# A change to a kernel

A Trainium2 kernel in raw Bass. Each change is traced through the code before it is run; then its result is given, and at the end why.

## The inputs

From the reference program:

~~~python
kernel_name = 'mk_xattn_seq_d2_seqx_r2_eb1a96'
~~~

The reference program's inputs, by name, type and shape:

~~~text
x: float32 [4, 1024, 1024]
ctx_2048: float32 [4, 64, 1024]
mask_Bx1xSxS2_ff0: float32 [4, 1, 1024, 64]
mask_BxS2_bf1: bool [4, 64]
L0_xattn_Wq: float32 [1024, 1024]
L0_xattn_bq: float32 [1024]
L0_xattn_Wk: float32 [1024, 256]
L0_xattn_bk: float32 [256]
L0_xattn_Wv: float32 [1024, 256]
L0_xattn_bv: float32 [256]
L0_xattn_Wo: float32 [1024, 1024]
L0_xattn_bo: float32 [1024]
L0_xattn_gamma: float32 [1024]
L0_xattn_beta: float32 [1024]
L1_xattn_Wq: float32 [1024, 1024]
L1_xattn_Wk: float32 [1024, 1024]
L1_xattn_Wv: float32 [1024, 1024]
L1_xattn_Wo: float32 [1024, 1024]
L1_xattn_ln_gamma: float32 [1024]
L1_xattn_ln_beta: float32 [1024]
L1_xattn_gate: float32 [1]
~~~

## The kernel

This version passes the check below. Parts that the changes do not touch are left out, as marked.

~~~python
from contextlib import ExitStack
import concourse.bass as bass
from concourse import mybir
F32 = mybir.dt.float32
F32R = mybir.dt.float32r
U8 = mybir.dt.uint8
ALU = mybir.AluOpType
ACT = mybir.ActivationFunctionType
AX_X = mybir.AxisListType.X
P = 128
BATCH, SEQ, D = 4, 1024, 1024
KEYS = 64
TOKENS = BATCH * SEQ
KT = D // P
BLK = 512
NBLK = TOKENS // BLK
TPB = BLK // P
NTILE = TOKENS // P
HALF = 512
H0, KVH0 = 32, 8
HD0 = D // H0
GRP = H0 // KVH0
# ... lines 23 to 28 left out
CTX = BATCH * KEYS
def f32(ap):
    return ap.bitcast(F32)
def three(nc, out, a, b, start, stop):
    nc.tensor.matmul(out, a[1], b[0], start=start, stop=False)
    nc.tensor.matmul(out, a[0], b[1], start=False, stop=False)
    return nc.tensor.matmul(out, a[0], b[0], start=False, stop=stop)
def row(ap, n):
    return ap.rearrange("(o n) -> o n", o=1).to_broadcast([P, n])
BASE = 17 * 1024
UNITS = NBLK * KT
SLOTS = 2 * NTILE
CHUNK = 256
NCHUNK = TOKENS // CHUNK
TAB, LEAD = 6, 4
def stored_in(u):
    v = u - 4 if u < UNITS + 2 else u - 5
    return [v] if 0 <= v < UNITS and u != UNITS + 2 else []
def after(eng, sem, n):
    if n > 0:
        eng.wait_ge(sem, n)
def program(nc, ps, ident, d, w):
    with ExitStack() as mem:
        def at(name, kb, shape, dt=F32):
            return nc.alloc_sbuf_tensor_at(name, shape, dt, offset=BASE + int(kb * 1024))
        def sem(name):
            return mem.enter_context(nc.semaphore("a_" + name))
        def sems(name, n):
            return [sem(f"{name}{i}") for i in range(n)]
# ... lines 58 to 64 left out
        wkr, wvr = at("wk0r", 168, [P, KT, KV0]), at("wv0r", 152, [P, KT, KV0])
        wk = [at("wk0h", 176, [P, KT, KV0], F32R), at("wk0l", 168, [P, KT, KV0], F32R)]
        wv = [at("wv0h", 184, [P, KT, KV0], F32R), at("wv0l", 152, [P, KT, KV0], F32R)]
        kst = [at(f"kst{h}", 136 + 2 * h, [P, BATCH, 2, KEYS], F32R) for h in range(2)]
        vst = [at(f"vst{r}", 140 + 2 * r, [P, KVH0, 2, HD0], F32R) for r in range(2)]
        kf, vf = at("kf", 202, [P, 2, CTX]), at("vf", 204, [P, 2, KV0])
        qs = [[at(f"qs{i}{x}", 152 + 4 * i + 2 * j, [P, TPB, P], F32R) for j, x in enumerate("hl")] for i in range(2)]
        kb = [at(f"kb{i}", 160 + 2 * i, [P, GRP, 2, KEYS], F32R) for i in range(2)]
        vb = [at(f"vb{i}", 164 + 2 * i, [P, 2, 2, P], F32R) for i in range(2)]
        pr = [at(f"pr{i}", 168 + 4 * i, [P, GRP, TPB, KEYS]) for i in range(2)]
        pTr = [at(f"pT{i}r", 176 + 8 * i, [P, 2, GRP, P]) for i in range(2)]
        pT = [[at(f"pT{i}h", 180 + 8 * i, [P, 2, GRP, P], F32R), at(f"pT{i}l", 176 + 8 * i, [P, 2, GRP, P], F32R)]
              for i in range(2)]
        ot = [at(f"ot{i}", 202 + 2 * i, [P, BLK]) for i in range(2)]
        mask = [at(f"mask{i}", 192 + i, [P, TPB, KEYS]) for i in range(2)]
        wor = at("wo0r", 64, [P, KT, D])
        wo = [at("wo0h", 0, [P, KT, D], F32R), at("wo0l", 64, [P, KT, D], F32R)]
        oc = [at(f"ocr{i}", o + 8, [P, KT, CHUNK]) for i, o in enumerate((128, 96))]
        oT = [[at(f"oc{i}h", o, [P, KT, CHUNK], F32R), at(f"oc{i}l", o + 8, [P, KT, CHUNK], F32R)]
              for i, o in enumerate((128, 96))]
# ... lines 85 to 99 left out
        def pieces(name, places):
            hi = [at(f"{name}{c}h", o, [P, 2, HALF], F32R) for c, o in enumerate(places)]
            lo = [at(f"{name}{c}l", o + 4, [P, 2, HALF], F32R) for c, o in enumerate(places)]
            return [hi, lo]
        A0 = (56, 112, 120, 152, 196, 160, 168, 180)
        A, B = pieces("A", A0), pieces("B", (0, 8, 16, 24, 64, 48, 40, 32))
# ... lines 106 to 116 left out
        def part(start, n):
            return small[:, start:start + n]
        bq, bk, bv_row, brow = part(0, KT), part(8, 2), at("bv", 128, [P, KV0]), at("brow", 129, [KT + 2, P])
# ... lines 120 to 124 left out
        rstd, nbias = part(118, 1), part(119, 1)
        gam1, bet1 = part(120, KT), part(128, KT)
        mx1, sm1, rs1, gate, gt = part(144, H1), part(160, H1), part(176, H1), part(192, 1), part(193, 1)
        Q = [ps[:, HALF * i:HALF * (i + 1)] for i in range(2)]
        S, TR = [ps[:, 1024:2048], ps[:, 2048:3072]], ps[:, 2048:3072]
        V = [ps[:, 3072 + HALF * i:][:, :HALF] for i in range(2)]
        C2 = ps[:, 0:2048]
        O, TT = Q, S[0]
        PJ = [TR[:, HALF * i:][:, :CTX] for i in range(2)]
        X = [V] + [[t[:, HALF * i:HALF * (i + 1)] for i in range(2)] for t in (TT, TR)]
        S1, O1 = [ps[:, 1024:2048], ps[:, 2048:3072]], V
        (ctx_ld, kv_ld0, kv_ld1, b_ld, bv_ld, b_turned, b_done, ones, ctx_t, ctx_hi, ctx_lo, kv_hi, kv_lo, k_done, v_done, kfull, k_hi, k_lo,
         vfull, v_hi, v_lo, kv_st, vv_st, wq_hi, wq_lo, x_turned, x_hi, x_lo, q_done, q_hi, q_lo, zeroed, mask_ld, scores,
         s_read, maxed, centered, exped, summed, recips, probs, p_turned, p_hi, p_lo, pv, o_ev) = (sem(n) for n in (
             "ctx_ld kv_ld0 kv_ld1 b_ld bv_ld b_turned b_done ones ctx_t ctx_hi ctx_lo kv_hi kv_lo k_done v_done kfull k_hi k_lo vfull v_hi "
             "v_lo kv_st vv_st wq_hi wq_lo x_turned x_hi x_lo q_done q_hi q_lo zeroed mask_ld scores s_read maxed centered "
             "exped summed recips probs p_turned p_hi p_lo pv o_ev").split())
        w_ld, x_ld, k_ld, v_ld, o_st = sems("w_ld", 4), sems("x_ld", 4), sems("k_ld", 2), sems("v_ld", 2), sems("o_st", 2)
        (wo_hi, wo_lo, c_ld, oc_hi, oc_lo, o_done, xbo, y_done, st_done, aggr, coef, applied, scaled, normed,
         wt_turned, wT_hi, wT_lo, w1_hi, w1_lo, wo1_turned, wo1_hi, wo1_lo, proj, bd_hi, bd_lo, outer, evac_a,
         evac_d) = (sem(n) for n in (
             "wo_hi wo_lo c_ld oc_hi oc_lo o_done xbo y_done st_done aggr coef applied scaled normed "
             "wt_turned wT_hi wT_lo w1_hi w1_lo wo1_turned wo1_hi wo1_lo proj bd_hi bd_lo outer evac_a evac_d").split())
# ... lines 148 to 166 left out
        def wq_early(u):
            return (2, 3) if u == 0 else ()
        def wq_late(u):
            return (4, 5) if u == 0 else (6,) if u == 3 else (7,) if u == 5 else ()
        def half(i):
            return slice(KT // 2 * i, KT // 2 * (i + 1))
        def next_x(u):
            t, g = divmod(u, KT)
            return 4 * (t + 1) + g // 2 if g % 2 == 0 and t + 1 < NBLK else None
        def wo_groups(u):
            return (u - (UNITS - 7),) if UNITS - 7 <= u < UNITS else ()
        def chunk0(u):
            i, r = divmod(u - 2 * KT - 14, 4)
            return i if 0 <= i < 4 and r == 0 else None
        def pairs(s):
            return range(3 * (s - 3), min(3 * (s - 2), 8))
        def place(f, r, i):
            pair, tile = 8 * f + r, 2 * ((8 * f + r) % 3) + i
            return ost_st[tile], 16 * (pair // 3)
        def table(h):
            return divmod(h - LEAD, TAB) if 0 <= h - LEAD < TAB * KT else (None, None)
        def load_x(eng, n):
            for a in range(4):
                eng.dma_start(xr[n % 4][32 * a:32 * (a + 1)], d["x"][P * n:P * (n + 1), 256 * a:256 * (a + 1)]
                              .rearrange("(t j) c -> j t c", t=TPB)).then_inc(x_ld[n % 4], 16)
        def sync(sp):
            def load_wq(c):
                sp.dma_start(wqr[:, :, 256 * c:256 * (c + 1)], w["Wq0"][:, 256 * c:256 * (c + 1)]
                             .rearrange("(p k) n -> p k n", k=KT)).then_inc(w_ld[c], 16)
            def load_wo(c):
                sp.dma_start(wor[:, :, 256 * c:256 * (c + 1)], w["Wo0"][:, 256 * c:256 * (c + 1)]
                             .rearrange("(k p) n -> p k n", p=P)).then_inc(w_ld[c], 16)
            def load_ctx(dst, done, rows=d["ctx"]):
                for b in range(BATCH):
                    sp.dma_start(dst[32 * b:32 * (b + 1)], rows[KEYS * b:KEYS * (b + 1), :]
                                 .rearrange("(r p) d -> p r d", r=2)).then_inc(done, 16)
            def store_norm():
                sp.wait_ge(n_applied, 2)
                for b in range(BATCH):
                    sp.dma_start(d["norm"][KEYS * b:KEYS * (b + 1), :].rearrange("(r p) d -> p r d", r=2),
                                 ctxe[32 * b:32 * (b + 1)]).then_inc(n_st, 16)
            def load_mask(t):
                sp.dma_start(mask[t % 2][:], d["mask"][BLK * t:BLK * (t + 1), :].rearrange("(p m) s -> p m s", m=TPB))\
                    .then_inc(mask_ld, 16)
# ... lines 211 to 234 left out
            def load_k(u):
                t, g = divmod(u, KT)
                for j in range(GRP):
                    sp.dma_start(f32(kb[u % 2][32 * j:32 * (j + 1), j]).rearrange("p x s -> p (x s)"),
                                 d["kv"][g // 4, t // 2, :, g % 4, :P]).then_inc(k_ld[u % 2], 16)
            def load_v(u):
                t, g = divmod(u, KT)
                for a in range(4):
                    sp.dma_start(f32(vb[u % 2][32 * a:32 * (a + 1), :, :, 32 * a:32 * (a + 1)]).rearrange("p c x d -> p (c x) d"),
                                 d["kv"][g // 4, t // 2, :, g % 4, P:].rearrange("p (q d) -> p q d", d=HD0))\
                        .then_inc(v_ld[u % 2], 16)
            def load_norm():
                for dst, name in ((gam1, "gamma1"), (bet1, "beta1")):
                    sp.dma_start(dst, w[name].rearrange("(p k) -> p k", k=KT)).then_inc(n_ld, 16)
            sp.wait_ge(zeroed, 4)
# ... lines 250 to 253 left out
            store_v()
            sp.wait_ge(vv_st, 16 * 4)
            load_v(0)
            load_v(1)
            def load_chunk(c):
                t, a = divmod(c, BLK // CHUNK)
                for i in range(2):
                    sp.wait_ge(o_st[i], 64 * 4 * (t + 1))
                after(sp, o_done, 4 * (c - 1))
                sp.dma_start(oc[c % 2][:], d["o"][t, :, :, CHUNK * a:CHUNK * (a + 1)].rearrange("g p c -> p g c"))\
                    .then_inc(oc_ld[c % 2], 16)
            def load_res(n):
                after(sp, y_done, 2 * (n - 1))
                sp.dma_start(xb[n % 2][:], d["x"][P * n:P * (n + 1), :]).then_inc(xb_ld[n % 2], 16)
            def load_wt(f):
                after(sp, wt_turned, 2 * f)
                for i, name in enumerate(("Wk1", "Wv1")):
                    for a in range(4):
                        sp.dma_start(wt[i][32 * a:32 * (a + 1)], w[name][P * f:P * (f + 1), 256 * a:256 * (a + 1)]
                                     .rearrange("(t j) c -> j t c", t=TPB)).then_inc(wt_ld[i], 16)
            def load_w1(f):
                if f == 0:
                    sp.wait_ge(pv, UNITS)
                    sp.wait_ge(n_turned, 2)
                after(sp, outer, 16 * (f - 1) + 8)
                sp.dma_start(wq1r[:], w["Wq1"][P * f:P * (f + 1), :]).then_inc(w1_ld[0], 16)
                sp.dma_start(wo1r[:], w["Wo1"].rearrange("(o p) c -> p o c", p=P)[:, :, P * f:P * (f + 1)])\
                    .then_inc(w1_ld[1], 16)
# ... lines 282 to 295 left out
            def store_x2(n):
                sp.wait_ge(normed, n + 1)
                sp.dma_start(d["x2"][P * n:P * (n + 1), :], y[n % 3][:]).then_inc(y_st[n % 3], 16)
            def slot(u):
                t, g = divmod(u, KT)
                if u == 64:
                    sp.wait_ge(q_done, UNITS)
                    for dst, name in ((bo0, "bo0"), (gam0, "gamma0"), (bet0, "beta0")):
                        sp.dma_start(dst[:], row(w[name], D)).then_inc(c_ld, 16)
                    load_chunk(1)
                    load_wt(0)
                if 1 <= u and u + 1 < UNITS:
                    sp.wait_ge(scores, u)
                    load_k(u + 1)
                if u < UNITS and (u == 1 or u and u % 2 == 0) and (n := 6 + u // 2) < NTILE:
                    sp.wait_ge(x_turned, n - 3)
                    load_x(sp, n)
                if 4 <= u <= UNITS + 1:
                    sp.wait_ge(pv, u - 3)
                    load_v(u - 2)
                if g == 2 and t + 1 < NBLK:
                    after(sp, s_read, 8 * t)
                    load_mask(t + 1)
                for v in stored_in(u):
                    sp.wait_ge(o_ev, v + 1)
                    for a in range(4):
                        sp.dma_start(d["o"][v // KT, v % KT].rearrange("(j p) c -> p j c", j=GRP)[:, :, P * a:P * (a + 1)],
                                     ot[v % 2][32 * a:32 * (a + 1)].rearrange("p (j c) -> p j c", j=GRP)).then_inc(o_st[v % 2], 16)
                if u == KT:
                    load_ctx(ctxe, n_ld)
                    load_norm()
                if u == 2 * KT + 9:
                    store_norm()
                if u == 2 * KT + 11:
                    sp.wait_ge(n_st, 64)
                    load_chunk(0)
                if u == UNITS - 8:
                    sp.wait_ge(q_done, UNITS - 8)
                    load_wo(0)
                if u == UNITS - 7:
                    load_wo(1)
                if u == UNITS - 4:
                    load_ctx(ctxn, n_back, d["norm"])
                if u == UNITS - 6:
                    load_wo(2)
                if u == UNITS - 5:
                    load_wo(3)
                if u == UNITS - 2:
                    load_res(0)
                    load_res(1)
# ... lines 346 to 365 left out
            def piece(src, c):
                n, q = divmod(c, 4)
                return src[256 * q:256 * (q + 1), HALF * n:HALF * (n + 1)].rearrange("(k p) n -> p k n", p=P)
            def piece_b(b, c, k):
                n, q = divmod(c, 4)
                return d["b"][b // 2].rearrange("f h (b p k) n -> (f h) b p k n", b=2, k=KT)\
                    [:, b % 2, :, 2 * q + k, HALF * n:HALF * (n + 1)]
            def turn_prob(u):
                sp.wait_ge(probs1, u + 1)
                sp.dma_start(d["p"][u % 2], prob[:].rearrange("p h s -> p (h s)")).then_inc(p1_st, 16)
            def load_pd(u):
                sp.wait_ge(p1_st, 16 * (u + 1))
                after(sp, p1_turned, u)
                for a in range(4):
                    sp.dma_start((pd if u else pd0)[32 * a:32 * (a + 1)], d["p"][u % 2, :, 256 * a:256 * (a + 1)]
                                 .rearrange("(t j) c -> j t c", t=TPB)).then_inc(pd_ld, 16)
            def load_a0(c):
                sp.dma_start(Ar[c][:], piece(d["a"][0], c)).then_inc(ab_ld[c // 2], 16)
# ... lines 384 to 391 left out
            def stored_x2(u):
                sp.wait_ge(y_st[u % 3], 16 * (u // 3 + 1))
            def load_xd(u):
                after(sp, x2_turned, u)
                stored_x2(u)
                for a in range(4):
                    sp.dma_start(xd[32 * a:32 * (a + 1)], d["x2"][P * u:P * (u + 1), 256 * a:256 * (a + 1)]
                                 .rearrange("(t j) c -> j t c", t=TPB)).then_inc(xd_ld, 16)
            def load_xt(u):
                stored_x2(u)
                sp.dma_start(xt[u % 2][:], d["x2"][P * u:P * (u + 1), :]).then_inc(x_ld[u % 4], 16)
# ... lines 403 to 460 left out
            def store_half(u, n):
                cols = slice(HALF * n, HALF * (n + 1))
                sp.wait_ge(out_done, 2 * u + n + 1)
                sp.dma_start(d["out"][P * u:P * (u + 1), cols], xt[u % 2][:, cols]).then_inc(stored[u % 4], 16)
            def store_out(u):
                sp.wait_ge(out_done, 2 * (u + 1))
                sp.dma_start(d["out"][P * u:P * (u + 1), :], xt[u % 2][:]).then_inc(stored[u % 4], 16)
# ... lines 468 to 479 left out
        def tensor(pe):
# ... lines 481 to 519 left out
            def slot(u):
                t, g = divmod(u, KT)
                def query(ks):
                    if ks[0] == 0:
                        if g == 0:
                            pe.wait_ge(x_lo, 4 * (t + 1))
                        after(pe, q_lo, u - 1)
                    for k in ks:
                        if t == 0 and k == 0:
                            pe.wait_ge(wq_lo, g + 1)
                        last = three(nc, Q[u % 2], [wq[x][:, k, P * g:P * (g + 1)] for x in (0, 1)],
                                     [xT[t % 2][x][:, k] for x in (0, 1)], k == 0, k == KT - 1)
                    if ks[-1] == KT - 1:
                        last.then_inc(q_done, 1)
                def values_of(v):
                    pe.wait_ge(p_lo, v + 1)
                    pe.wait_ge(v_ld[v % 2], 16 * 4 * (v // 2 + 1))
                    after(pe, o_ev, v - 1)
                    for c in range(2):
                        last = three(nc, V[v % 2], [vb[v % 2][:, c, x] for x in (0, 1)], [pT[v % 2][x][:, c].rearrange("p j n -> p (j n)") for x in (0, 1)],
                                     c == 0, c == 1)
                    last.then_inc(pv, 1)
                if u < UNITS:
                    query(range(0, 4))
                if 4 <= u < UNITS + 2:
                    values_of(u - 4)
                if u < UNITS:
                    query(range(4, 6))
                if 1 <= u <= UNITS:
                    v = u - 1
                    if u < UNITS:
                        pe.wait_ge(q_lo, v + 1)
                    pe.wait_ge(k_ld[v % 2], 16 * GRP * (v // 2 + 1))
                    after(pe, s_read, v - 1)
                    if v == 1:
                        pe.wait_ge(vfull, 2)
                    if u == UNITS:
                        half_tile(0, range(3))
                        pe.wait_ge(q_lo, v + 1)
                    for m in range(TPB):
                        last = three(nc, S[v % 2][:, 256 * m:256 * (m + 1)], [qs[v % 2][x][:, m] for x in (0, 1)],
                                     [kb[v % 2][:, :, x] for x in (0, 1)], True, True)
                    last.then_inc(scores, 1)
                if u < UNITS:
                    query(range(6, KT))
                else:
                    if u >= UNITS + SLOTS - 2:
                        logits(u - (UNITS + SLOTS - 2))
                    half_tile(u - UNITS, range(KT) if u > UNITS else range(3, KT))
                if 1 <= u - UNITS < 3:
                    turn_norm(u - UNITS - 1)
                if 2 <= u - UNITS < 4:
                    values_of(u - 4)
            def half_tile(h, ks):
                n, half = divmod(h, 2)
                c, a = divmod(n, 2)
                if ks[0] == 0:
                    if h % 4 == 0:
                        pe.wait_ge(oc_lo, 2 * c + 4)
                    if h < 2:
                        pe.wait_ge(wo_lo, 4 * (h + 1))
                    if h == 0:
                        pe.wait_ge(q_lo, UNITS - 1)
                    after(pe, y_done, h - 1)
                for k in ks:
                    last = three(nc, O[half], [oT[c % 2][x][:, k, P * a:P * (a + 1)] for x in (0, 1)],
                                 [wo[x][:, k, HALF * half:HALF * (half + 1)] for x in (0, 1)], k == 0, k == KT - 1)
                if ks[-1] == KT - 1:
                    last.then_inc(o_done, 1)
# ... lines 589 to 683 left out
        def scalar(act):
            def split_x(n):
                act.wait_ge(x_turned, n + 1)
                t, m = divmod(n, TPB)
                c = slice(P * m, P * (m + 1))
                nc.scalar.copy(xT[t % 2][0][:, :, c], xTr[t % 2][:, :, c]).then_inc(x_hi, 1)
            def split_wq(g):
                c = slice(P * g, P * (g + 1))
                act.wait_ge(w_ld[g // 2], 16)
                nc.scalar.copy(wq[0][:, :, c], wqr[:, :, c]).then_inc(wq_hi, 1)
            def split_wo(g):
                c = slice(P * g, P * (g + 1))
                act.wait_ge(w_ld[g // 2], 32)
                act.wait_ge(q_done, UNITS - KT + g + 1)
                nc.scalar.copy(wo[0][:, :, c], wor[:, :, c]).then_inc(wo_hi, 1)
            def norm_rows(r):
                act.wait_ge(n_coef, 5)
                nc.scalar.activation(ctxe[:, r], ctxe[:, r], ACT.Identity, scale=crstd[:, r:r + 1], bias=cnb[:, r:r + 1])\
                    .then_inc(n_applied, 1)
# ... lines 703 to 740 left out
            for r in range(2):
                act.wait_ge(vfull, r + 1)
                nc.scalar.copy(vst[r][:, :, 0, :], vf[:, r].rearrange("p (g d) -> p g d", g=KVH0)).then_inc(v_hi, 1)
            act.wait_ge(b_done, 1)
            def slot(u):
                if 2 <= u < UNITS + 2:
                    v = u - 2
                    act.wait_ge(centered, v + 1)
                    e = pr[v % 2][:].rearrange("p j m s -> p (j m s)")
                    nc.scalar.activation(e, e, ACT.Exp).then_inc(exped, 1)
                if u < UNITS:
                    for g in wq_early(u):
                        split_wq(g)
                    if (n := next_x(u)) is not None:
                        split_x(n)
                    for g in wo_groups(u):
                        split_wo(g)
                for v in stored_in(u):
                    act.wait_ge(pv, v + 1)
                    after(act, o_st[v % 2], 64 * (v // 2))
                    nc.scalar.copy(ot[v % 2][:].rearrange("p (j i m) -> p j i m", j=GRP, m=TPB),
                                   V[v % 2].rearrange("p (j m i) -> p j i m", j=GRP, m=TPB)).then_inc(o_ev, 1)
                if u < UNITS:
                    act.wait_ge(q_done, u + 1)
                    after(act, scores, u - 1)
                    nc.scalar.activation(qs[u % 2][0][:], Q[u % 2].rearrange("p (n m) -> p m n", m=TPB), ACT.Identity,
                                         bias=bq[:, u % KT:u % KT + 1]).then_inc(q_hi, 1)
                    for g in wq_late(u):
                        split_wq(g)
                    if u == UNITS - 1:
                        split_wo(KT - 1)
                    if u - 2 * KT in (6, 7):
                        norm_rows(u - 2 * KT - 6)
                if u in (UNITS + 1, UNITS + 2):
                    norm_columns(u - (UNITS + 1))
                if 2 <= u < UNITS + 2:
                    v = u - 2
                    act.wait_ge(p_turned, v + 1)
                    nc.scalar.copy(pT[v % 2][0][:], pTr[v % 2][:]).then_inc(p_hi, 1)
                if (i := chunk0(u)) is not None:
                    chunk_hi(0, i, 2)
            def chunk_hi(c, i, size=4):
                act.wait_ge(oc_ld[c % 2], 16 * (c // 2 + 1))
                after(act, o_done, 4 * (c - 1))
                nc.scalar.copy(oT[c % 2][0][:, size * i:size * (i + 1)], oc[c % 2][:, size * i:size * (i + 1)]).then_inc(oc_hi, 1)
            def affine(n):
                act.wait_ge(coef, 4 * (n + 1))
                nc.scalar.activation(y[n % 3][:], y[n % 3][:], ACT.Identity, scale=rstd, bias=nbias).then_inc(applied, 1)
            def diagonal(f, i):
                act.wait_ge(proj, 2 * f + i + 1)
                after(act, outer, 16 * (f - 1) + 8 * (i + 1))
                nc.scalar.copy(bd[i][0][:].rearrange("p b (r i) -> p b r i", r=2),
                               PJ[i].rearrange("p (r b i) -> p b r i", r=2, b=BATCH)).then_inc(bd_hi, 1)
# ... lines 794 to 797 left out
                def split_wt(f, i):
                    act.wait_ge(wt_turned, 2 * f + i + 1)
                    after(act, proj, 2 * f + i)
                    nc.scalar.copy(wT[0][:], wTr[:]).then_inc(wT_hi, 1)
# ... lines 802 to 835 left out
            def split_a0(c):
                act.wait_ge(ab_ld[c // 2], 32)
                nc.scalar.copy(A[0][c][:], Ar[c][:]).then_inc(a_hi, 1)
# ... lines 839 to 858 left out
            def split_x2(u):
                act.wait_ge(x2_turned, u + 1)
                nc.scalar.copy(x2T[0][:], x2r[:]).then_inc(x2_hi, 1)
            def exponential(u):
                act.wait_ge(centered1, u + 1)
                nc.scalar.activation(prob[:], prob[:], ACT.Exp).then_inc(exped1, 1)
            def prob_hi(u):
                act.wait_ge(p1_turned, u + 1)
                after(act, o1_done, 2 * (u - 1))
                nc.scalar.copy(probT[u % 2][0][:], probr[u % 2][:]).then_inc(p1_hi, 1)
# ... lines 869 to 916 left out
        def vector(dve):
            def turn_x(n):
                t, m = divmod(n, TPB)
                dve.wait_ge(x_ld[n % 4], 64 * (n // 4 + 1))
                after(dve, q_done, KT * (t - 1))
                nc.vector.transpose(xTr[t % 2][:, :, P * m:P * (m + 1)].rearrange("p k (t j) -> p t k j", t=TPB),
                                    xr[n % 4][:].rearrange("p t (i k) -> p t k i", k=KT)).then_inc(x_turned, 1)
# ... lines 924 to 929 left out
            def split_ctx(dst, i, n):
                dve.wait_ge(ctx_hi, n)
                nc.vector.tensor_tensor(dst[1][:, 2 * i:2 * i + 2, :], C2[:, HALF * i:HALF * (i + 1)]
                                        .rearrange("p (k c) -> p k c", k=2), f32(dst[0][:, 2 * i:2 * i + 2, :]),
                                        ALU.subtract).then_inc(ctx_lo, 1)
            def split_wq(g):
                c = slice(P * g, P * (g + 1))
                dve.wait_ge(wq_hi, g + 1)
                nc.vector.tensor_tensor(wq[1][:, :, c], wqr[:, :, c], f32(wq[0][:, :, c]), ALU.subtract).then_inc(wq_lo, 1)
            def split_wo(g):
                c = slice(P * g, P * (g + 1))
                dve.wait_ge(wo_hi, g + 1)
                nc.vector.tensor_tensor(wo[1][:, :, c], wor[:, :, c], f32(wo[0][:, :, c]), ALU.subtract).then_inc(wo_lo, 1)
            def norm_stats(i):
                r, n = divmod(i, 2)
                dve.wait_ge(n_ld, 32 + 64)
                nc.vector.bn_stats(cst[:, r, n], ctxe[:, r, HALF * n:HALF * (n + 1)]).then_inc(n_stat, 1)
# ... lines 947 to 968 left out
            for r in range(2):
                dve.wait_ge(v_hi, r + 1)
                nc.vector.tensor_tensor(vst[r][:, :, 1, :], vf[:, r].rearrange("p (g d) -> p g d", g=KVH0),
                                        f32(vst[r][:, :, 0, :]), ALU.subtract).then_inc(v_lo, 1)
            def slot(u):
                if 1 <= u <= UNITS and (n := next_x(u - 1)) is not None:
                    split_x(n)
                if 2 <= u < UNITS + 2:
                    v = u - 2
                    dve.wait_ge(exped, v + 1)
                    nc.vector.tensor_reduce(sm, pr[v % 2][:].rearrange("p j m s -> p (j m) s"), AX_X, ALU.add)\
                        .then_inc(summed, 1)
                    dve.wait_ge(summed, v + 1)
                    after(dve, probs, v)
                    nc.vector.reciprocal(rs, sm).then_inc(recips, 1)
                if u < UNITS and (n := next_x(u)) is not None:
                    turn_x(n)
                for g in wq_early(u):
                    split_wq(g)
                if u == 2 * KT + 2:
                    dve.wait_ge(n_stat, 4)
                    for r in range(2):
                        nc.vector.bn_aggr(cmv[:, r], cst[:, r]).then_inc(n_aggr, 1)
                if 1 <= u <= UNITS:
                    v = u - 1
                    t = v // KT
                    p = pr[v % 2]
                    if v % KT == 0:
                        dve.wait_ge(mask_ld, 16 * (t + 1))
                    dve.wait_ge(scores, v + 1)
                    nc.vector.tensor_tensor(p[:].rearrange("p j m s -> p m j s"),
                                            S[v % 2].rearrange("p (m j s) -> p m j s", m=TPB, j=GRP),
                                            mask[t % 2][:].unsqueeze(2).to_broadcast([P, TPB, GRP, KEYS]), ALU.add)\
                        .then_inc(s_read, 1)
                    dve.wait_ge(s_read, v + 1)
                    after(dve, centered, v)
                    nc.vector.tensor_reduce(mx, p[:].rearrange("p j m s -> p (j m) s"), AX_X, ALU.max).then_inc(maxed, 1)
                if 2 <= u < UNITS + 2:
                    v = u - 2
                    dve.wait_ge(probs, v + 1)
                    after(dve, pv, v - 1)
                    nc.vector.transpose(pTr[v % 2][:].rearrange("p b j n -> p b (j n)").rearrange("p b (h i) -> p h b i", i=32),
                                        pr[v % 2][:].rearrange("p j m (b i) -> p (j m) b i", b=2)).then_inc(p_turned, 1)
                if u < UNITS:
                    dve.wait_ge(q_hi, u + 1)
                    nc.vector.scalar_tensor_tensor(out=qs[u % 2][1][:], in0=Q[u % 2].rearrange("p (n m) -> p m n", m=TPB), scalar=bq[:, u % KT:u % KT + 1],
                                                   in1=f32(qs[u % 2][0][:]), op0=ALU.add, op1=ALU.subtract).then_inc(q_lo, 1)
                for g in wq_late(u):
                    split_wq(g)
                for g in wo_groups(u):
                    split_wo(g)
                if u == UNITS - 1:
                    split_wo(KT - 1)
                if u in range(KT + 3, KT + 11, 2):
                    norm_stats((u - KT - 3) // 2)
                if (i := chunk0(u - 1)) is not None:
                    dve.wait_ge(oc_hi, i + 1)
                    nc.vector.tensor_tensor(oT[0][1][:, 2 * i:2 * i + 2], oc[0][:, 2 * i:2 * i + 2],
                                            f32(oT[0][0][:, 2 * i:2 * i + 2]), ALU.subtract).then_inc(oc_lo, 1)
                if u == UNITS:
                    v = UNITS - 2
                    dve.wait_ge(p_hi, v + 1)
                    nc.vector.tensor_tensor(pT[v % 2][1][:], pTr[v % 2][:], f32(pT[v % 2][0][:]), ALU.subtract).then_inc(p_lo, 1)
            def gamma(n):
                dve.wait_ge(applied, n + 1)
                nc.vector.tensor_tensor(y[n % 3][:], y[n % 3][:], gam0[:], ALU.mult).then_inc(scaled, 1)
            def diagonal(f, i):
                dve.wait_ge(bd_hi, 2 * f + i + 1)
                nc.vector.tensor_tensor(bd[i][1][:].rearrange("p b (r i) -> p b r i", r=2),
                                        PJ[i].rearrange("p (r b i) -> p b r i", r=2, b=BATCH),
                                        f32(bd[i][0][:]).rearrange("p b (r i) -> p b r i", r=2), ALU.subtract).then_inc(bd_lo, 1)
            def out_slot(h):
                n, half = divmod(h, 2)
                if h == 0:
                    dve.wait_ge(c_ld, 48)
                def split_wt(f, i):
                    dve.wait_ge(wT_hi, 2 * f + i + 1)
                    nc.vector.tensor_tensor(wT[1][:], wTr[:], f32(wT[0][:]), ALU.subtract).then_inc(wT_lo, 1)
                f, s = table(h)
                if f is not None and s == 0:
                    split_wt(f, 0)
                f, s = table(h - 1)
                if f is not None:
# ... lines 1052 to 1056 left out
                    elif s == 2:
                        dve.wait_ge(wo1_hi, f + 1)
                        nc.vector.tensor_tensor(woT[1][:], TT, f32(woT[0][:]), ALU.subtract).then_inc(wo1_lo, 1)
                        diagonal(f, 1)
                if half == 0 and n:
# ... lines 1062 to 1064 left out
                if half == 0:
                    dve.wait_ge(xbo, n + 1)
                    after(dve, y_st[n % 3], 16 * (n // 3))
                nc.vector.tensor_tensor(y[n % 3][:, cols], O[half], xb[n % 2][:, cols], ALU.add).then_inc(y_done, 1)
                dve.wait_ge(y_done, h + 1)
                if half == 0:
# ... lines 1071 to 1101 left out
            def low(which, b, c):
                dve.wait_ge(b_hi if which else a_hi, B0.index(c) + 1 if which and b == 0 else KT * b + c + 1)
                M = B if which else A
                src = Ar[c] if b == 0 and which == 0 else raw[c]
                nc.vector.tensor_tensor(M[1][c][:], src[:], f32(M[0][c][:]), ALU.subtract).then_inc(b_loo if which else a_loo, 1)
            def turn_x2(u):
                dve.wait_ge(xd_ld, 64 * (u + 1))
                after(dve, keys, u)
                nc.vector.transpose(x2r[:].rearrange("p k (t j) -> p t k j", t=TPB),
                                    xd[:].rearrange("p t (i k) -> p t k i", k=KT)).then_inc(x2_turned, 1)
# ... lines 1112 to 1120 left out
            def total(u):
                dve.wait_ge(exped1, u + 1)
                nc.vector.tensor_reduce(sm1, prob[:], AX_X, ALU.add).then_inc(summed1, 1)
                dve.wait_ge(summed1, u + 1)
                nc.vector.reciprocal(rs1, sm1).then_inc(recips1, 1)
# ... lines 1126 to 1132 left out
            def prob_lo(u):
                dve.wait_ge(p1_hi, u + 1)
                nc.vector.tensor_tensor(probT[u % 2][1][:], probr[u % 2][:], f32(probT[u % 2][0][:]), ALU.subtract).then_inc(p1_lo, 1)
            def turn_prob(u):
                dve.wait_ge(pd_ld, 64 * (u + 1))
                after(dve, o1_done, 2 * (u - 1))
                nc.vector.transpose(probr[u % 2][:].rearrange("p k (t j) -> p t k j", t=TPB),
                                    (pd if u else pd0)[:].rearrange("p t (i k) -> p t k i", k=KT)).then_inc(p1_turned, 1)
# ... lines 1141 to 1203 left out
        def gpsimd(pool):
# ... lines 1205 to 1215 left out
            for i in range(2):
                pool.wait_ge(kv_hi, i + 1)
                nc.gpsimd.tensor_tensor(wk[1][:, half(i)], wkr[:, half(i)], f32(wk[0][:, half(i)]), ALU.subtract).then_inc(kv_lo, 1)
            for i in range(2):
                pool.wait_ge(kv_hi, i + 3)
                nc.gpsimd.tensor_tensor(wv[1][:, half(i)], wvr[:, half(i)], f32(wv[0][:, half(i)]), ALU.subtract).then_inc(kv_lo, 1)
            def norm_coefficients(step):
                if step == 0:
                    pool.wait_ge(n_aggr, 2)
                    nc.gpsimd.tensor_scalar(crstd, cmv[:, :, 1], EPS1, None, ALU.add).then_inc(n_coef, 1)
                elif step == 1:
                    pool.wait_ge(n_coef, 1)
                    for r in range(2):
                        nc.gpsimd.tensor_tensor(crstd[:, r:r + 1], crstd[:, r:r + 1], mhalf, ALU.pow).then_inc(n_coef, 1)
                else:
                    pool.wait_ge(n_coef, 3)
                    for r in range(2):
                        nc.gpsimd.tensor_scalar(cnb[:, r:r + 1], cmv[:, r, 0:1], crstd[:, r:r + 1], -1.0, ALU.mult, ALU.mult)\
                            .then_inc(n_coef, 1)
            def norm_lo(i):
                pool.wait_ge(n_hi, i + 1)
                nc.gpsimd.tensor_tensor(normT[1][:, 4 * i:4 * i + 4], normTr[:, 4 * i:4 * i + 4],
                                        f32(normT[0][:, 4 * i:4 * i + 4]), ALU.subtract).then_inc(n_lo, 1)
            def slot(u):
                def heads(v):
                    return pr[v % 2][:].rearrange("p j m s -> p (j m) s")
                if 3 <= u < UNITS + 3 and u != UNITS + 1:
                    v = u - 3
                    pool.wait_ge(p_hi, v + 1)
                    nc.gpsimd.tensor_tensor(pT[v % 2][1][:], pTr[v % 2][:], f32(pT[v % 2][0][:]), ALU.subtract).then_inc(p_lo, 1)
                if 2 <= u < UNITS + 2:
                    v = u - 2
                    pool.wait_ge(recips, v + 1)
                    nc.gpsimd.tensor_tensor(heads(v), heads(v), rs.unsqueeze(2).to_broadcast([P, TPB * GRP, KEYS]), ALU.mult)\
                        .then_inc(probs, 1)
                if 1 <= u <= UNITS:
                    v = u - 1
                    pool.wait_ge(maxed, v + 1)
                    nc.gpsimd.tensor_tensor(heads(v), heads(v), mx.unsqueeze(2).to_broadcast([P, TPB * GRP, KEYS]), ALU.subtract)\
                        .then_inc(centered, 1)
                if u - 2 * KT in (3, 4, 5):
                    norm_coefficients(u - 2 * KT - 3)
                if u in (UNITS + 3, UNITS + 4):
                    norm_lo(u - (UNITS + 3))
            def chunk_lo(c, i):
                part_ = slice(4 * i, 4 * (i + 1))
                pool.wait_ge(oc_hi, 2 * c + 2 + i + 1)
                nc.gpsimd.tensor_tensor(oT[c % 2][1][:, part_], oc[c % 2][:, part_], f32(oT[c % 2][0][:, part_]),
                                        ALU.subtract).then_inc(oc_lo, 1)
            def residual(n):
                pool.wait_ge(xb_ld[n % 2], 16 * (n // 2 + 1))
                nc.gpsimd.tensor_tensor(xb[n % 2][:], xb[n % 2][:], bo0[:], ALU.add).then_inc(xbo, 1)
            def coefficients(n):
                pool.wait_ge(aggr, n + 1)
# ... lines 1270 to 1276 left out
            def beta(n):
                pool.wait_ge(scaled, n + 1)
                nc.gpsimd.tensor_tensor(y[n % 3][:], y[n % 3][:], bet0[:], ALU.add).then_inc(normed, 1)
# ... lines 1280 to 1305 left out
            def low(which, b, c):
                pool.wait_ge(b_hi if which else a_hi, KT * b + c + 1)
                M = B if which else A
                src = Ar[c] if b == 0 and which == 0 else raw[c]
                nc.gpsimd.tensor_tensor(M[1][c][:], src[:], f32(M[0][c][:]), ALU.subtract).then_inc(b_loe if which else a_loe, 1)
            def split_x2(u):
                pool.wait_ge(x2_hi, u + 1)
                nc.gpsimd.tensor_tensor(x2T[1][:], x2r[:], f32(x2T[0][:]), ALU.subtract).then_inc(x2_lo, 1)
            def prob_lo(u):
                pool.wait_ge(p1_hi, u + 1)
                nc.gpsimd.tensor_tensor(probT[u % 2][1][:], probr[u % 2][:], f32(probT[u % 2][0][:]), ALU.subtract).then_inc(p1_lo, 1)
            def center(u):
                pool.wait_ge(maxed1, u + 1)
                nc.gpsimd.tensor_tensor(prob[:], prob[:], mx1.unsqueeze(2).to_broadcast([P, H1, KEYS]), ALU.subtract)\
                    .then_inc(centered1, 1)
            def scale(u):
                pool.wait_ge(recips1, u + 1)
                nc.gpsimd.tensor_tensor(prob[:], prob[:], rs1.unsqueeze(2).to_broadcast([P, H1, KEYS]), ALU.mult)\
                    .then_inc(probs1, 1)
            def prepare(h):
                if h == SLOTS - 5:
                    split_x2(0)
# ... lines 1328 to 1353 left out
        with nc.Block() as block:
            @block.sync
            def _(sp):
                sync(sp)
            @block.tensor
            def _(pe):
                tensor(pe)
            @block.scalar
            def _(act):
                scalar(act)
            @block.vector
            def _(dve):
                vector(dve)
            @block.gpsimd
            def _(pool):
                gpsimd(pool)
def build(nc, i, out):
    d = {
        "o": nc.dram_tensor("o_scratch", [NBLK, KT, P, BLK], F32).ap(),
        "x2": nc.dram_tensor("x2_scratch", [TOKENS, D], F32).ap(),
        "kv": nc.dram_tensor("kv_scratch", [2, BATCH, HD0, GRP, 2 * P], F32).ap(),
        "a": nc.dram_tensor("a_scratch", [BATCH, D, D], F32).ap(),
        "b": nc.dram_tensor("b_scratch", [BATCH // 2, KT, 2, P, D], F32).ap(),
        "x": i["x"].rearrange("b s d -> (b s) d"),
        "ctx": i["ctx_2048"].rearrange("b s d -> (b s) d"),
        "p": nc.dram_tensor("p_scratch", [2, P, D], F32).ap(),
        "norm": nc.dram_tensor("norm_scratch", [CTX, D], F32).ap(),
        "km": i["mask_BxS2_bf1"],
        "gate": i["L1_xattn_gate"],
        "out": out.rearrange("b s d -> (b s) d"),
        "mask": i["mask_Bx1xSxS2_ff0"].rearrange("b o s k -> (b o s) k"),
    }
    w = {"Wk1": i["L1_xattn_Wk"], "Wv1": i["L1_xattn_Wv"], "Wq1": i["L1_xattn_Wq"], "Wo1": i["L1_xattn_Wo"],
         "gamma1": i["L1_xattn_ln_gamma"], "beta1": i["L1_xattn_ln_beta"]}
    for n in ("Wq", "Wk", "Wv", "Wo", "bq", "bk", "bv", "bo", "gamma", "beta"):
        w[n + "0"] = i["L0_xattn_" + n]
    with ExitStack() as mem:
        ident = mem.enter_context(nc.sbuf_tensor("ident", [P, P], F32))
        ps = mem.enter_context(nc.psum_tensor("ps", [P, 8 * HALF], F32))
        program(nc, ps, ident, d, w)
_INS = ['x', 'ctx_2048', 'mask_Bx1xSxS2_ff0', 'mask_BxS2_bf1', 'L0_xattn_Wq', 'L0_xattn_bq', 'L0_xattn_Wk',
# ... lines 1395 to 1397 left out
def kernel(**inputs):
# ... lines 1399 to 1404 left out
    for name in _INS:
        a = _np.ascontiguousarray(inputs[name])
        arrays[f"in_{name}_dram"] = a
        args[name] = nc.dram_tensor(f"in_{name}_dram", a.shape, _mybir.dt.from_np(a.dtype), kind="ExternalInput").ap()
    out = nc.dram_tensor("out_0_dram", (BATCH, SEQ, D), F32, kind="ExternalOutput").ap()
# ... lines 1410 to 1413 left out
~~~

## The check

Each version is built for the chip and then run in the instruction-level simulator with its race detector on. The run must end, and the outputs must be finite and agree with the reference within bounds. A version can fail by a data race, a semaphore race, a deadlock, NaN or inf, wrong values, a read of memory that it has not written, or a refusal by the build. The simulator fills memory that was never written with NaN and refuses most reads of bytes that still belong to an earlier tile.

## Change 1, to the kernel above

~~~diff
--- before.py
+++ after.py
@@ -68,14 +68,14 @@
         kst = [at(f"kst{h}", 136 + 2 * h, [P, BATCH, 2, KEYS], F32R) for h in range(2)]
         vst = [at(f"vst{r}", 140 + 2 * r, [P, KVH0, 2, HD0], F32R) for r in range(2)]
         kf, vf = at("kf", 202, [P, 2, CTX]), at("vf", 204, [P, 2, KV0])
-        qs = [[at(f"qs{i}{x}", 152 + 4 * i + 2 * j, [P, TPB, P], F32R) for j, x in enumerate("hl")] for i in range(2)]
+        qs = [at(f"qs{x}", 152 + 2 * j, [P, TPB, P], F32R) for j, x in enumerate("hl")]
         kb = [at(f"kb{i}", 160 + 2 * i, [P, GRP, 2, KEYS], F32R) for i in range(2)]
-        vb = [at(f"vb{i}", 164 + 2 * i, [P, 2, 2, P], F32R) for i in range(2)]
+        vb = [at(f"vb{i}", 164 + 2 * i, [P, 2, 2, 2, HD0], F32R) for i in range(2)]
         pr = [at(f"pr{i}", 168 + 4 * i, [P, GRP, TPB, KEYS]) for i in range(2)]
         pTr = [at(f"pT{i}r", 176 + 8 * i, [P, 2, GRP, P]) for i in range(2)]
         pT = [[at(f"pT{i}h", 180 + 8 * i, [P, 2, GRP, P], F32R), at(f"pT{i}l", 176 + 8 * i, [P, 2, GRP, P], F32R)]
               for i in range(2)]
-        ot = [at(f"ot{i}", 202 + 2 * i, [P, BLK]) for i in range(2)]
+        ot = [at(f"ot{i}", o, [P, 2, BLK]) for i, o in enumerate((202, 156))]
         mask = [at(f"mask{i}", 192 + i, [P, TPB, KEYS]) for i in range(2)]
         wor = at("wo0r", 64, [P, KT, D])
         wo = [at("wo0h", 0, [P, KT, D], F32R), at("wo0l", 64, [P, KT, D], F32R)]
@@ -128,6 +128,7 @@
         Q = [ps[:, HALF * i:HALF * (i + 1)] for i in range(2)]
         S, TR = [ps[:, 1024:2048], ps[:, 2048:3072]], ps[:, 2048:3072]
         V = [ps[:, 3072 + HALF * i:][:, :HALF] for i in range(2)]
+        VV = ps[:, 3072:4096]
         C2 = ps[:, 0:2048]
         O, TT = Q, S[0]
         PJ = [TR[:, HALF * i:][:, :CTX] for i in range(2)]
@@ -135,10 +136,10 @@
         S1, O1 = [ps[:, 1024:2048], ps[:, 2048:3072]], V
         (ctx_ld, kv_ld0, kv_ld1, b_ld, bv_ld, b_turned, b_done, ones, ctx_t, ctx_hi, ctx_lo, kv_hi, kv_lo, k_done, v_done, kfull, k_hi, k_lo,
          vfull, v_hi, v_lo, kv_st, vv_st, wq_hi, wq_lo, x_turned, x_hi, x_lo, q_done, q_hi, q_lo, zeroed, mask_ld, scores,
-         s_read, maxed, centered, exped, summed, recips, probs, p_turned, p_hi, p_lo, pv, o_ev) = (sem(n) for n in (
+         s_read, maxed, centered, exped, summed, recips, probs, p_turned, p_hi, p_lo, pv, o_ev, o_sum) = (sem(n) for n in (
              "ctx_ld kv_ld0 kv_ld1 b_ld bv_ld b_turned b_done ones ctx_t ctx_hi ctx_lo kv_hi kv_lo k_done v_done kfull k_hi k_lo vfull v_hi "
              "v_lo kv_st vv_st wq_hi wq_lo x_turned x_hi x_lo q_done q_hi q_lo zeroed mask_ld scores s_read maxed centered "
-             "exped summed recips probs p_turned p_hi p_lo pv o_ev").split())
+             "exped summed recips probs p_turned p_hi p_lo pv o_ev o_sum").split())
         w_ld, x_ld, k_ld, v_ld, o_st = sems("w_ld", 4), sems("x_ld", 4), sems("k_ld", 2), sems("v_ld", 2), sems("o_st", 2)
         (wo_hi, wo_lo, c_ld, oc_hi, oc_lo, o_done, xbo, y_done, st_done, aggr, coef, applied, scaled, normed,
          wt_turned, wT_hi, wT_lo, w1_hi, w1_lo, wo1_turned, wo1_hi, wo1_lo, proj, bd_hi, bd_lo, outer, evac_a,
@@ -240,7 +241,7 @@
             def load_v(u):
                 t, g = divmod(u, KT)
                 for a in range(4):
-                    sp.dma_start(f32(vb[u % 2][32 * a:32 * (a + 1), :, :, 32 * a:32 * (a + 1)]).rearrange("p c x d -> p (c x) d"),
+                    sp.dma_start(f32(vb[u % 2][32 * a:32 * (a + 1), :, :, a % 2]).rearrange("p c x d -> p (c x) d"),
                                  d["kv"][g // 4, t // 2, :, g % 4, P:].rearrange("p (q d) -> p q d", d=HD0))\
                         .then_inc(v_ld[u % 2], 16)
             def load_norm():
@@ -257,8 +258,7 @@
             load_v(1)
             def load_chunk(c):
                 t, a = divmod(c, BLK // CHUNK)
-                for i in range(2):
-                    sp.wait_ge(o_st[i], 64 * 4 * (t + 1))
+                sp.wait_ge(o_sum, 16 * (t + 1))
                 after(sp, o_done, 4 * (c - 1))
                 sp.dma_start(oc[c % 2][:], d["o"][t, :, :, CHUNK * a:CHUNK * (a + 1)].rearrange("g p c -> p g c"))\
                     .then_inc(oc_ld[c % 2], 16)
@@ -318,9 +318,11 @@
                     load_mask(t + 1)
                 for v in stored_in(u):
                     sp.wait_ge(o_ev, v + 1)
-                    for a in range(4):
-                        sp.dma_start(d["o"][v // KT, v % KT].rearrange("(j p) c -> p j c", j=GRP)[:, :, P * a:P * (a + 1)],
-                                     ot[v % 2][32 * a:32 * (a + 1)].rearrange("p (j c) -> p j c", j=GRP)).then_inc(o_st[v % 2], 16)
+                    for i, name in enumerate(("o", "ol")):
+                        for a in range(2):
+                            rows = slice(64 * i + 32 * a, 64 * i + 32 * (a + 1))
+                            sp.dma_start(d[name][v // KT, v % KT].rearrange("(j p) (h a c) -> p h a j c", j=GRP, h=2, a=2)[:, :, a],
+                                         ot[v % 2][rows].rearrange("p h (j c) -> p h j c", j=GRP)).then_inc(o_st[v % 2], 16)
                 if u == KT:
                     load_ctx(ctxe, n_ld)
                     load_norm()
@@ -534,17 +536,17 @@
                 def values_of(v):
                     pe.wait_ge(p_lo, v + 1)
                     pe.wait_ge(v_ld[v % 2], 16 * 4 * (v // 2 + 1))
-                    after(pe, o_ev, v - 1)
-                    for c in range(2):
-                        last = three(nc, V[v % 2], [vb[v % 2][:, c, x] for x in (0, 1)], [pT[v % 2][x][:, c].rearrange("p j n -> p (j n)") for x in (0, 1)],
-                                     c == 0, c == 1)
+                    after(pe, o_ev, v)
+                    for n, (c, x) in enumerate(((0, 1), (0, 0), (1, 1), (1, 0))):
+                        for h in range(2):
+                            rows = slice(64 * h, 64 * (h + 1))
+                            last = nc.tensor.matmul(V[h], vb[v % 2][rows, c].rearrange("p x a d -> p (x a d)"),
+                                                    pT[v % 2][x][rows, c].rearrange("p j n -> p (j n)"), start=n == 0, stop=n == 3)
                     last.then_inc(pv, 1)
                 if u < UNITS:
-                    query(range(0, 4))
+                    query(range(0, 6))
                 if 4 <= u < UNITS + 2:
                     values_of(u - 4)
-                if u < UNITS:
-                    query(range(4, 6))
                 if 1 <= u <= UNITS:
                     v = u - 1
                     if u < UNITS:
@@ -557,8 +559,11 @@
                         half_tile(0, range(3))
                         pe.wait_ge(q_lo, v + 1)
                     for m in range(TPB):
-                        last = three(nc, S[v % 2][:, 256 * m:256 * (m + 1)], [qs[v % 2][x][:, m] for x in (0, 1)],
-                                     [kb[v % 2][:, :, x] for x in (0, 1)], True, True)
+                        for n, (x, y) in enumerate(((1, 0), (0, 1), (0, 0))):
+                            for r in range(2):
+                                rows = slice(64 * r, 64 * (r + 1))
+                                last = nc.tensor.matmul(S[v % 2].rearrange("p (j m s) -> p j m s", j=GRP, m=TPB)[:, 2 * r:2 * r + 2, m], qs[x][rows, m],
+                                                        kb[v % 2][rows, 2 * r:2 * r + 2, y], start=n == 0, stop=n == 2)
                     last.then_inc(scores, 1)
                 if u < UNITS:
                     query(range(6, KT))
@@ -758,12 +763,12 @@
                 for v in stored_in(u):
                     act.wait_ge(pv, v + 1)
                     after(act, o_st[v % 2], 64 * (v // 2))
-                    nc.scalar.copy(ot[v % 2][:].rearrange("p (j i m) -> p j i m", j=GRP, m=TPB),
-                                   V[v % 2].rearrange("p (j m i) -> p j i m", j=GRP, m=TPB)).then_inc(o_ev, 1)
+                    nc.scalar.copy(ot[v % 2][:].rearrange("p h (j i m) -> p (h j) i m", j=GRP, m=TPB),
+                                   VV.rearrange("p (j m i) -> p j i m", j=2 * GRP, m=TPB)).then_inc(o_ev, 1)
                 if u < UNITS:
                     act.wait_ge(q_done, u + 1)
-                    after(act, scores, u - 1)
-                    nc.scalar.activation(qs[u % 2][0][:], Q[u % 2].rearrange("p (n m) -> p m n", m=TPB), ACT.Identity,
+                    after(act, scores, u)
+                    nc.scalar.activation(qs[0][:], Q[u % 2].rearrange("p (n m) -> p m n", m=TPB), ACT.Identity,
                                          bias=bq[:, u % KT:u % KT + 1]).then_inc(q_hi, 1)
                     for g in wq_late(u):
                         split_wq(g)
@@ -996,9 +1001,9 @@
                     if v % KT == 0:
                         dve.wait_ge(mask_ld, 16 * (t + 1))
                     dve.wait_ge(scores, v + 1)
-                    nc.vector.tensor_tensor(p[:].rearrange("p j m s -> p m j s"),
-                                            S[v % 2].rearrange("p (m j s) -> p m j s", m=TPB, j=GRP),
-                                            mask[t % 2][:].unsqueeze(2).to_broadcast([P, TPB, GRP, KEYS]), ALU.add)\
+                    nc.vector.tensor_tensor(p[:].rearrange("p j m s -> p j (m s)"),
+                                            S[v % 2].rearrange("p (j c) -> p j c", j=GRP),
+                                            mask[t % 2][:].rearrange("p m s -> p (m s)").unsqueeze(1).to_broadcast([P, GRP, TPB * KEYS]), ALU.add)\
                         .then_inc(s_read, 1)
                     dve.wait_ge(s_read, v + 1)
                     after(dve, centered, v)
@@ -1011,8 +1016,8 @@
                                         pr[v % 2][:].rearrange("p j m (b i) -> p (j m) b i", b=2)).then_inc(p_turned, 1)
                 if u < UNITS:
                     dve.wait_ge(q_hi, u + 1)
-                    nc.vector.scalar_tensor_tensor(out=qs[u % 2][1][:], in0=Q[u % 2].rearrange("p (n m) -> p m n", m=TPB), scalar=bq[:, u % KT:u % KT + 1],
-                                                   in1=f32(qs[u % 2][0][:]), op0=ALU.add, op1=ALU.subtract).then_inc(q_lo, 1)
+                    nc.vector.scalar_tensor_tensor(out=qs[1][:], in0=Q[u % 2].rearrange("p (n m) -> p m n", m=TPB), scalar=bq[:, u % KT:u % KT + 1],
+                                                   in1=f32(qs[0][:]), op0=ALU.add, op1=ALU.subtract).then_inc(q_lo, 1)
                 for g in wq_late(u):
                     split_wq(g)
                 for g in wo_groups(u):
@@ -1042,6 +1047,8 @@
                 if h == 0:
                     dve.wait_ge(c_ld, 48)
                 def split_wt(f, i):
+                    if f == 0 and i == 0:
+                        dve.wait_ge(o_st[1], 64 * UNITS // 2)
                     dve.wait_ge(wT_hi, 2 * f + i + 1)
                     nc.vector.tensor_tensor(wT[1][:], wTr[:], f32(wT[0][:]), ALU.subtract).then_inc(wT_lo, 1)
                 f, s = table(h)
@@ -1239,6 +1246,12 @@
             def slot(u):
                 def heads(v):
                     return pr[v % 2][:].rearrange("p j m s -> p (j m) s")
+                if u >= KT + 5 and u % KT == 5 and (u - 5) // KT <= NBLK:
+                    t = (u - 5) // KT - 1
+                    for i in range(2):
+                        pool.wait_ge(o_st[i], 64 * 4 * (t + 1))
+                    nc.gpsimd.dma_start(*(d[name][t].rearrange("g p c -> (g p c)").rearrange("(q e) -> q e", q=P) for name in ("o", "ol")),
+                                        accum_op=ALU.add).then_inc(o_sum, 16)
                 if 3 <= u < UNITS + 3 and u != UNITS + 1:
                     v = u - 3
                     pool.wait_ge(p_hi, v + 1)
@@ -1370,6 +1383,7 @@
 def build(nc, i, out):
     d = {
         "o": nc.dram_tensor("o_scratch", [NBLK, KT, P, BLK], F32).ap(),
+        "ol": nc.dram_tensor("ol_scratch", [NBLK, KT, P, BLK], F32).ap(),
         "x2": nc.dram_tensor("x2_scratch", [TOKENS, D], F32).ap(),
         "kv": nc.dram_tensor("kv_scratch", [2, BATCH, HD0, GRP, 2 * P], F32).ap(),
         "a": nc.dram_tensor("a_scratch", [BATCH, D, D], F32).ap(),
~~~

### Trace

1. Hunks, in order.
- `qs`: two pairs become one pair at 152 and 154 KiB. `vb` becomes [P,2,2,2,32], 1 KiB. `ot` becomes [P,2,512], 4 KiB, at 202 and 156.
- `VV` names PSUM columns 3072–4095, two banks. Semaphore `o_sum` is new.
- `load_v` writes block `a % 2`. `load_chunk` waits on `o_sum` instead of `o_st`.
- Stores go to `o` and `ol`, two DMAs each.
- `values_of` uses 64-row halves, one bank per half, and waits `o_ev` at v. `query(range(0, 6))` comes first.
- Scores use 64-row halves with column layout (j m s).
- ACT copies `VV` and waits `scores` at u before `qs`. The DVE mask add takes the new layout, and q_lo writes `qs[1]`.
- DVE `split_wt(0,0)` gains a wait on `o_st[1]`. Pool gains an accumulating DMA. `ol_scratch` is new.

2. Does one `qs` pair order correctly? ACT at slot u does `after(act, scores, u)`. Scores count u is raised by unit u-1, issued in PE slot u, so the last reader of the old `qs` has finished. DVE writes `qs[1]` after `q_hi`, which follows that wait. At u=1, PE issues scores of v=0 (count 1) before `query(range(6, KT))`, whose end gives q_done 2. ACT needs both, and neither needs ACT slot 1. At u=63, scores count 63 comes from PE slot 63, again before ACT's wait. No cycle appears.

3. Scores in PSUM. `S` is 1024 columns in two banks. With (j m s), j has stride 256, so j=0,1 lie in the first bank and j=2,3 in the second. Row half r writes `[:, 2 * r:2 * r + 2, m]`, that is bank r only. The Trainium skill's PSUM page says that different row tiles may not write one bank at the same time; here each row tile has its own.
A start at m=1 clears written-bits over the whole bank, but the m=0 groups are complete and data stays. The group is n=0..2 per (m, r), with no interleaving inside a bank. Operands are lhsT [64,128], rhs [64,2,64] and out [128,2,64], which fit. `kb` rows 64r..64r+63 meet heads 2r and 2r+1, with zeros off the diagonal as before.

4. Mask add: `S` is viewed as [P,4,256], `mask` [P,4,64] is flattened to 256 and broadcast over j, and `p` flattens (m s). The index m*64+s agrees on all three, so values match the old formula.

5. Values. In `vb[rows, c]`, partition block a writes `a % 2`; c, x, a and d have strides 128, 64, 32 and 1, so flattening gives 128 columns. Output partition is 64x+32(a%2)+d, bank is h = a//2. For block a=3: rows 96–127 are in h=1, column block 1, as wanted. Four matmuls (c, x of P) accumulate with start at n=0 and stop at n=3. The hi half and lo half of V sit on partitions 0–63 and 64–127; the product with V lo and P lo is an extra small term. Each half has its own bank.

6. Is the whole `VV` free when rewritten? `after(pe, o_ev, v)` waits for v-1's copy, and `pv` is raised by the last matmul; matmuls complete in program order by the skill's TensorE page. First trip: v=0 needs no wait; v=1 in PE slot 5 needs o_ev 1, ACT slot 4. Tail: v=62 in PE slot 66 needs o_ev 62, which ACT gives in slot 65. v=63 in PE slot 67 needs o_ev 63, from v=62 in ACT slot 67, after pv 63 from PE slot 66. The printed part of ACT slot 67 before that copy has no wait on PE slot 67.

7. ACT copy shapes: `VV` (j m i) with j=8 is h*4+j; `ot` (h j) has stride 128 over 1024 elements, so it merges. Store rows 64i+32a go to columns (2h+a)*128+c of `o` or `ol`. Old column block was a in 0..3; 2h+a agrees. Both sides are [32,2,4,128]. That is a four-dimensional DMA where the old one had three; its innermost run is contiguous, and the Trainium skill does not say a limit that refuses it.

8. `o_st`: two names times two DMAs times 16 is 64 per unit, as before. Reuse of `ot[v % 2]` waits 64*(v//2): at v=2, 64. All 64 can only come from v=0, since v=2's store follows ACT. Pool waits 256*(t+1) on each; v=8's stores follow ACT's own 256 wait, so the counts cannot mix.

9. Accumulation. Trips are u=13 (t=0), 21, ... 69 (t=7). At u=13, v=7 is stored in SP slot 11, needing p_lo 8 from Pool slot 10, so Pool can wait there. Operands are `o` as destination and `ol` as source, each [128,4096], on GpSimd, where accumulate is allowed. Each `o` element is named once.
Could u=69 be unreached? The Pool loop is left out; `norm_lo` shows 68 is reached, and no printed line shows the bound. If it stopped at 68, `load_chunk(14)` would wait for 128 for ever.

10. `o_sum` is shared by eight DMAs. `load_chunk(0)` at SP slot 27 waits 16 while the t=1 sum, issued in Pool slot 21, may be running. The skill's DMA page warns that shared semaphores in flight can mix. Is that a failure here? `mask_ld` has the same shape in printed lines: `load_mask(2)` requires only s_read 8, while the wait for mask 1 precedes s_read 9. That alone is no proof of safety, but it shows that the check has met same-queue increments on one semaphore; the sums are also a block of eight slots apart. The risk stays open but small.

11. Space reuse. `ot0` covers 202–206, over `kf` and `vf`. DVE's `v_lo` reads of `vf` precede its slots; ACT writes `ot0` only after pv 1, which follows `p_turned`. `kf` was consumed to make the kv scratch that load_k needs before scores. `ot1` at 156–160 lies over the old `qs1` and the upper half of `wv0l`; its first write is in slot 5, later than the old `qs1` write in slot 1.
Late: DVE waits `o_st[1]` at 2048 before `wT[1]`. Table step 0 is h=4, beside slot 68, where v=63 is stored. ACT's copy there needs pv 64, from PE slot 67, which does not need wT. The SP tail is left out in part, as are tenants of these addresses.
That same wait implies that v=63 was evacuated, so products derived from `wT` that land in `X[0]` follow it.

12. Zeroing of the reshaped `vb` is in left-out lines; `zeroed` still reaches 4 before the loads. Smaller `vb` stays inside its old 2 KiB. A memset with fixed axis names would be refused, but nothing printed shows one.

13. Weighing: no printed line leads to a failure. The riskiest new access is the accumulating DMA on `o`, closed by Pool's two `o_st` waits before it and `sp.wait_ge(o_sum, 16 * (t + 1))` after. Remaining doubts are Pool's loop bound, the shared `o_sum`, and unseen tenants of 156–160 and 204–206. The forecast is a pass.

Verdict before the run: it passes the check (chance of passing: 70 in 100).

### Result

The version was refused by the build.

~~~text
AssertionError: dma_start(accum_op=add): each DMA descriptor would accumulate 16384 source elements, over the DGE compute engine's limit of 2048 (NEURON_ISA_TPB_DMA_MAX_CCE_ELEMENT); on TRN2 such a descriptor aborts, hangs or returns wrong sums. Pass max_dma_last_dim=8192 (bytes) or smaller to split the rows.
  line 1380, in program: @block.gpsimd
  line 1382, in _: gpsimd(pool)
  line 1347, in gpsimd: slot(u)
  line 1253, in slot: nc.gpsimd.dma_start(*(d[name][t].rearrange("g p c -> (g p c)").rearrange("(q e) -> q e", q=P) for name in ("o", "ol")),
~~~

## Trying a fix

The build refuses Pool's new sum: one descriptor would accumulate 16384 elements, the limit is 2048. `d["o"][t]` holds 8 * 128 * 512 = 524288 fp32 elements; `q=P` gives rows of 4096, twice the limit. 16384 is such a row's bytes, or four merged rows' elements; the printed text does not tell which. Step 9 checked the engine, names and order, but not this limit. The DMA must be cut below merging, so the named `max_dma_last_dim=8192`, 2048 fp32 values, serves better than another `rearrange`. No other printed DMA accumulates. Step 10's doubt is mended too: sum t=1 starts in Pool slot 21, ordered neither after sum t=0's increments nor after `load_chunk(0)`'s wait for 16. Pool must wait for the earlier sums, because `mask_ld` is no parallel: `scores` 10 before `load_mask(2)` implies DVE's mask wait through `q_lo`.

~~~diff
--- before.py
+++ after.py
@@ -1249,8 +1249,9 @@
                 if u >= KT + 5 and u % KT == 5 and (u - 5) // KT <= NBLK:
                     t = (u - 5) // KT - 1
+                    after(pool, o_sum, 16 * t)
                     for i in range(2):
                         pool.wait_ge(o_st[i], 64 * 4 * (t + 1))
                     nc.gpsimd.dma_start(*(d[name][t].rearrange("g p c -> (g p c)").rearrange("(q e) -> q e", q=P) for name in ("o", "ol")),
-                                        accum_op=ALU.add).then_inc(o_sum, 16)
+                                        accum_op=ALU.add, max_dma_last_dim=8192).then_inc(o_sum, 16)
                 if 3 <= u < UNITS + 3 and u != UNITS + 1:
                     v = u - 3
~~~

Pieces of 2048 fp32 elements meet the limit exactly, and each element is still named once. The sum of t now starts only after `o_sum` reached 16 * t, so no later increment can fill an earlier count. That wait rests on DMAs that need nothing further from Pool, so it closes no cycle. Left over are Pool's loop bound, which must reach slot 69, unseen tenants under `ot[1]`, and races that the refusal hid. A pass is more likely than not. Chance of passing: 71 in 100.

The patched version passed the check.

The run confirms that `max_dma_last_dim=8192` cures the refusal and that the last sum is reached; the patched version was not run on a chip. `after(pool, o_sum, 16 * t)` was not tested alone. It gives up the overlap of one sum with the next. One reading in the try is corrected: by "16384 source elements" the message counts elements, hence four rows, not one row's bytes.

## Why change 1 failed

The deciding rule is that an accumulating DMA descriptor may cover at most 2048 elements. The Trainium skill's DMA page gives that CCE maximum for trn2. Before the change no printed DMA accumulated: `o` was stored and loaded by plain copies, which do not use that unit, so long contiguous rows were allowed.

`after(pool, o_sum, 16 * t)` has no part in this refusal. Its rule is the one for a semaphore shared by DMAs: an increment that a wait did not count must be ordered after that wait, or after the increments that the wait counted.

On a chip. The build refuses this version, so no program exists and nothing reaches a chip.

The trace in hindsight. Step 9 is where the trace went wrong. It wrote "Operands are `o` as destination and `ol` as source, each [128,4096], on GpSimd, where accumulate is allowed", so it had the row length in hand, but it tested only the engine, the waits and that each `o` element is named once. Comparing 4096 with the CCE maximum on the skill's DMA page would have given a forecast of failure. Step 13 then ranked this DMA the riskiest access but closed it with semaphore waits alone. Its statement that no printed line leads to a failure is false.

Step 10 closed weakly. It leaned on same-queue increments and a distance of eight slots, and neither orders these increments. Its likeness to `mask_ld` fails too, because there a chain of waits puts the later load after the earlier wait. The patched version does not have that doubt. Whether the checker would have objected without the added wait is not run.

To carry over. When a change adds `accum_op` to a DMA, count the contiguous elements that one descriptor can cover and compare them with the CCE maximum of 2048, besides checking the issuing engine and the waits.
